# Two-layer block: linear scan, expert FFN, attention and quantised FFN

A Trainium2 kernel in raw Bass, and a series of changes to it. Each change is traced through the code, then its result is given.

A prologue loads the constants, runs the state scan for all four sequences at once on VectorE, stores it to `h_all`, and quantises and transposes the three FFN weights. Each engine then runs its own `Fori` over the four sequences: SP moves data, PE multiplies and transposes through the eight banks of `PS`, ScalarE evacuates banks and evaluates Exp, Relu and Silu, VectorE does norms, routing, maxima and quantisation, and Pool moves the row maxima into `Qs`. Many SBUF regions serve several phases under different names, such as `XT` and `MT`, or `R`, `OT` and `Ql`. Order between engines comes from semaphores: each `Flow` counts a fixed number `per` of increments per trip, and a wait in trip `b` asks for `b * per + n`.

## The inputs

The reference program's inputs, by name, type and shape:

~~~text
L0_attn_x: float32 [4, 1024, 256]
L0_attn_A: float32 [16]
L0_attn_W_b: float32 [16, 256]
L0_attn_b_b: float32 [16]
L0_attn_W_c: float32 [256, 16]
L0_attn_b_c: float32 [256]
L0_attn_D: float32 [256]
L0_attn_W_t: float32 [1, 256]
L0_attn_b_t: float32 [1]
L0_attn_W_o: float32 [256, 256]
L0_attn_b_o: float32 [256]
L0_ffn_Wg: float32 [256, 8]
L0_ffn_W1: float32 [8, 256, 512]
L0_ffn_b1: float32 [8, 512]
L0_ffn_W2: float32 [8, 512, 256]
L0_ffn_b2: float32 [8, 256]
L1_attn_ln_w: float32 [256]
L1_attn_ln_b: float32 [256]
L1_attn_W_qkv: float32 [256, 768]
L1_attn_b_qkv: float32 [768]
L1_attn_W_proj: float32 [256, 256]
L1_attn_b_proj: float32 [256]
L1_ffn_w_gate: float32 [704, 256]
L1_ffn_w_up: float32 [704, 256]
L1_ffn_w_down: float32 [256, 704]
~~~

## The kernel

This version passes the check below.

~~~python
from contextlib import ExitStack
import numpy as np
import concourse.bass as bass
from concourse import mybir
F32 = mybir.dt.float32
F32R = mybir.dt.float32r
U32 = mybir.dt.uint32
ALU = mybir.AluOpType
ACT = mybir.ActivationFunctionType
AX = mybir.AxisListType
P = 128
B, S, D = 4, 1024, 256
N = 16
TT = S // P
DC = D // P
HALF = 512
NH = S // HALF
E, HID = 8, 512
HC = HID // P
HEADS, DH = 16, 16
G = 4
NG = HEADS // G
CH = P // DH
KT = S // P
STACK = 4 * DH
KROWS = STACK + 2
I = 704
IH = I // 2
BLK = 16
IC = (I + P - 1) // P
WP = 88
WT = I // WP
LN_EPS = 1e-5
STEP = float(2 ** 22 + 16)
BIG = 3.0e38
class Flow:
    def __init__(self, sem, per):
        self.sem, self.per, self.seen = sem, per, 0
    def inc(self, ins, times=1, by=1):
        ins.then_inc(self.sem, by)
        self.seen += times * by
    def wait(self, eng, b, n):
        eng.wait_ge(self.sem, b * self.per + n)
def transformer(nc, xT, state_cols, WtT, WbT, Wc4, WoT, Dv, bo, sel, Wg, W1, b1, W2, b2, rev,
                lnw_d, lnb_d, Wqkv, bqkv_d, Wproj, bproj, w_gate, w_up, w_down, ident_d, out):
    ctx = ExitStack()
    with ctx:
        def sb(name, shape, dt=F32):
            return ctx.enter_context(nc.sbuf_tensor(name, shape, dt))
        def sem(name):
            return ctx.enter_context(nc.semaphore(name))
        ident = sb("ident", [P, P])
        ones_row = sb("ones_row", [1, P])
        Gm = sb("Gm", [P, DC, D])
        Hm = sb("Hm", [32, D])
        wg_sb = sb("wg_sb", [P, DC, E])
        b1_sb = sb("b1_sb", [P, E * HC])
        b2_sb = sb("b2_sb", [E, D])
        rev_sb = sb("rev_sb", [P, TT, E])
        lnw = sb("lnw", [P, DC])
        lnb = sb("lnb", [P, DC])
        wqkv = sb("wqkv", [P, DC, 3 * D])
        bqkv = sb("bqkv", [P, 3 * DC])
        wproj = sb("wproj", [P, DC, D])
        bproj_sb = sb("bproj_sb", [1, D])
        wgT = sb("wgT", [P, DC, I])
        wuT = sb("wuT", [P, DC, I])
        wdT = sb("wdT", [P, IC, D])
        X = sb("X", [P, TT, D])
        XT = sb("XT", [P, DC, S])
        st = sb("st", [P, TT, 6])
        mv = sb("mv", [P, TT, 2])
        ve = sb("ve", [P, TT])
        lnv = sb("lnv", [P, TT])
        y0 = sb("y0", [P, TT])
        yt = sb("yt", [P, TT])
        rstd = sb("rstd", [P, TT])
        rt = sb("rt", [P, 8, TT, E])
        r1 = sb("r1", [P, 8, TT])
        Sc = sb("Sc", [P, TT, E])
        Qs = sb("Qs", [KROWS, 2, G, S], F32R)
        Ks = sb("Ks", [KROWS, 2, G, S], F32R)
        Qh = sb("Qh", [P, DC, S], F32R)
        Kh = sb("Kh", [P, DC, S], F32R)
        Ql1 = sb("Ql1", [P, S])
        Kl1 = sb("Kl1", [P, S])
        V = sb("V", [P, KT, HEADS, 32])
        Pb = sb("Pb", [P, 2, G, HALF])
        OT = sb("OT", [P, NG, S])
        MX = sb("MX", [P, TT, G, 2])
        NM = sb("NM", [P, TT, G])
        NMs = sb("NMs", [P, TT, G, 2], F32R)
        MR = sb("MR", [2 * G, S], F32R)
        zr = sb("zr", [2, 2, 256])
        rc = sb("rc", [P, HEADS])
        R = OT[:, 0:2, :].rearrange("p g s -> p (g s)").rearrange("p (t d) -> p t d", t=TT)
        Vf = V[:, :, :, :].rearrange("p k h c -> p (k h c)")
        OTf = OT[:, :, :].rearrange("p g s -> p (g s)")
        Pf = [Pb[:, k, :, :].rearrange("p g n -> p (g n)") for k in range(2)]
        R2 = Vf[:, 0:TT * D].rearrange("p (t d) -> p t d", t=TT)
        W1r = [Pb[:, k, 0:2, :] for k in range(2)]
        W2r = [Pf[k][:, 2 * HALF:].rearrange("p (c d) -> p c d", d=D) for k in range(2)]
        HTb = [OTf[:, 2 * S:].rearrange("p (c n) -> p c n", n=HALF), Vf[:, 0:2 * S].rearrange("p (c n) -> p c n", n=HALF)]
        ST = Vf[0:E, 2 * S:3 * S]
        hst = Vf[0:32, 2 * S:3 * S]
        Ql = [OT[:, 3, :], Ql1[:, :]]
        Kl = [OT[:, 2, :], Kl1[:, :]]
        QX = Pb[:, 0, 0, :]
        ON = [Pb[:, k, 0, 0:D] for k in range(2)]
        MT = XT
        XQ = Pf[0]
        XW = Pf[1]
        SGb, Hb, qn_h, qm_h, HQ = (OTf[:, k * I:(k + 1) * I] for k in range(5))
        HT = Pf[1][:, 0:IC * P].rearrange("p (c n) -> p c n", c=IC)
        qmx = sb("qmx", [P, TT * D // BLK])
        qsc = sb("qsc", [P, TT * D // BLK])
        qin = sb("qin", [P, TT * D // BLK])
        PS = ctx.enter_context(nc.psum_tensor("PS", [P, 8, HALF], F32))
        def h_dram(name, shape):
            return nc.dram_tensor(name, shape, F32, kind="Internal").ap()
        h_all = h_dram("h_all", [B * 32, S])
        s_const = sem("s_const")
        s_pro = sem("s_pro")
        s_proA = sem("s_proA")
        s_proT = sem("s_proT")
        s_hst = sem("s_hst")
        s_wq = sem("s_wq")
        s_wtr = sem("s_wtr")
        s_wev = sem("s_wev")
        s_one = sem("s_one")
        GS = 16 * (8 * G + 1)
        UN = TT * G * 2
        flows = dict(
            xin=16 * 2, l0=TT, rcp=TT, ve=5, rs=10, xn=TT * 5, trp=4 * 2 + 4, xt=4 * 2 + 4,
            lg=1, dd=1, ee=1, sc=1, stp=1, stv=1, b2p=TT,
            wld0=E * 16, wld1=E * 16, hp=E * 8, hv=4 + E * 8, yp=E * TT, yv=(E + 1) * TT,
            qkp=8, qka=8, qkv=8, vp=TT, vv=TT, stk0=2 * GS, stk1=2 * GS, mrow=16 * G * NG,
            ap=UN * NG, mx=UN * NG, nms=NG, mtp=NG * 2, mtv=NG * 2,
            bp=32 * NG, ex=32 * NG, pv=16 * NG, ov=2 * NG,
            op=TT, on=TT, mp=TT, mt=TT, pr=TT, rr=TT,
            xq=1, gup=TT, sg=TT, hh=TT, hq=TT, htp=TT, htv=TT, dp=TT, dr=TT,
            outd=16, chain=0,
        )
        F = {k: Flow(sem("f_" + k), v) for k, v in flows.items()}
        CHAIN = 159
        F["chain"].per = CHAIN
        spare = {k: sem("s_held_" + k) for k in ("sp", "pool", "act", "dve")}
        def hold(eng, name):
            eng.sem_inc(spare[name], 1)
        block = ctx.enter_context(nc.Block())
        xT_all = Qh[:, :, :].bitcast(F32)
        hh_sb = OTf[:, 0:S]
        aa = OTf[:, 2 * S + HALF:3 * S + HALF]
        bu = Vf[:, 3 * S:4 * S]
        wt_sb = Vf[:, 0:64].rearrange("p (c n) -> p c n", c=DC)
        wb_sb = Vf[:, 64:128].rearrange("p (c n) -> p c n", c=DC)
        wc_sb = Vf[:, 128:192].rearrange("p (c n) -> p c n", c=DC)
        wo_sb = Vf[:, 192:192 + 2 * D].rearrange("p (c n) -> p c n", c=DC)
        cols = sb("cols", [P, 7])
        bo_sb = sb("bo_sb", [1, D])
        sel_sb = sb("sel_sb", [1, 32])
        WN = [Pf[0][0:WP, :].rearrange("p (t k) -> p t k", t=WT),
              Pf[1][0:WP, :].rearrange("p (t k) -> p t k", t=WT),
              OTf[:, S:S + DC * I].rearrange("p (t k) -> p t k", t=DC)]
        WQ1 = Vf[:, S:3 * S]
        WQ2 = XT[:, :, :].rearrange("p c s -> p (c s)")
        turns = []
        for w, wT in enumerate((wgT, wuT)):
            for c in range(DC):
                for a in range(2):
                    turns.append(([(0, P, q * WP, WN[w][:, 4 * a + q, c * P:(c + 1) * P], WP) for q in range(4)],
                                  wT[:, c, a * IH:(a + 1) * IH], P, IH))
        for c in range(IC):
            k = min(P, I - c * P)
            turns.append(([(0, k, q * P, WN[2][:, q, c * P:c * P + k], P) for q in range(DC)], wdT[0:k, c, :], k, D))
        N_CONST = 16 * 22
        PRO_END = 130
        @block.sync
        def _(sp):
            def load(dst, src):
                sp.dma_start(dst, src).then_inc(s_const, 16)
            load(wt_sb, WtT.rearrange("(c p) n -> p c n", p=P))
            load(wb_sb, WbT.rearrange("(c p) n -> p c n", p=P))
            load(wc_sb, Wc4.rearrange("(c p) n -> p c n", p=P))
            load(wo_sb, WoT.rearrange("(c p) n -> p c n", p=P))
            load(cols[:, 0:4], state_cols)
            load(cols[:, 4:6], Dv)
            load(bo_sb[:, :], bo)
            load(sel_sb[:, :], sel)
            load(ident[:, :], ident_d)
            load(wg_sb[:, :, :], Wg.rearrange("(c p) n -> p c n", p=P))
            load(b1_sb[:, :], b1)
            load(b2_sb[:, :], b2)
            load(rev_sb[:, :, :], rev.rearrange("p (t e) -> p t e", t=TT))
            load(lnw[:, :], lnw_d)
            load(lnb[:, :], lnb_d)
            load(wqkv[:, :, :], Wqkv.rearrange("(c p) n -> p c n", p=P))
            load(bqkv[:, :], bqkv_d)
            load(wproj[:, :, :], Wproj.rearrange("(c p) n -> p c n", p=P))
            load(bproj_sb[:, :], bproj)
            load(WN[0], w_gate.rearrange("(t p) k -> p t k", p=WP))
            load(WN[1], w_up.rearrange("(t p) k -> p t k", p=WP))
            load(WN[2], w_down.rearrange("(t p) k -> p t k", p=P))
            for b in range(B):
                if b:
                    sp.wait_ge(s_proT, 1 + 2 * b)
                sp.dma_start(xT_all, xT.rearrange("(c p) s -> p c s", p=P)[:, :, b * S:(b + 1) * S]
                             ).then_inc(s_wq, 16)
            sp.wait_ge(s_one, 2)
            for k in range(2):
                for j in range(G):
                    for h in range(S // 256):
                        sp.dma_start(Ks[STACK:KROWS, k, j, h * 256:(h + 1) * 256].bitcast(F32), zr[:, 1, :]
                                     ).then_inc(s_one, 16)
            sp.wait_ge(s_pro, 100)
            sp.dma_start(h_all, hh_sb).then_inc(s_hst, 16)
            sp.wait_ge(s_hst, 16)
            sp.wait_ge(s_wev, len(turns))
            with sp.Fori(0, B) as b:
                f = F["xin"]
                f.inc(sp.dma_start(XT[:, :, :], xT.rearrange("(c p) s -> p c s", p=P)[:, :, bass.ds(b * S, S)]), by=16)
                f.inc(sp.dma_start(hst, h_all[bass.ds(b * 32, 32), :]), by=16)
                for e in range(E):
                    k = e % 2
                    if e >= 2:
                        F["yp"].wait(sp, b, (e - 1) * TT)
                    F[f"wld{k}"].inc(sp.dma_start(W1r[k], W1[e].rearrange("(c p) n -> p c n", p=P)), by=16)
                    F[f"wld{k}"].inc(sp.dma_start(W2r[k], W2[e].rearrange("(c p) n -> p c n", p=P)), by=16)
                F["qkv"].wait(sp, b, 8)
                for g in range(NG):
                    k = g % 2
                    if g >= 2:
                        F["pv"].wait(sp, b, 16 * (g - 1))
                    for j in range(G):
                        h = G * g + j
                        c, r = h // CH, (h % CH) * DH
                        qh, kh = Qh[r:r + DH, c, :].bitcast(F32), Kh[r:r + DH, c, :].bitcast(F32)
                        ql, kl = Ql[c][r:r + DH, :], Kl[c][r:r + DH, :]
                        for row, (qp, kp) in enumerate(((qh, kh), (ql, kh), (qh, kl), (ql, kl))):
                            for dst, src in ((Qs, qp), (Ks, kp)):
                                F[f"stk{k}"].inc(sp.dma_start(dst[row * DH:(row + 1) * DH, k, j, :].bitcast(F32), src), by=16)
                    F[f"stk{k}"].inc(sp.dma_start(
                        Qs[STACK:KROWS, k, :, :].rearrange("p g (h n) -> p (g h) n", n=256).bitcast(F32),
                        zr[:, 0:1, :].to_broadcast([2, G * S // 256, 256])), by=16)
                F["dr"].wait(sp, b, TT)
                F["xn"].wait(sp, b, 5 * TT)
                F["outd"].inc(sp.dma_start(out.rearrange("(n p) d -> p n d", p=P)[:, bass.ds(b * TT, TT), :],
                                           X[:, :, :]), by=16)
                F["outd"].wait(sp, b, 16)
                hold(sp, "sp")
        @block.gpsimd
        def _(pool):
            pool.memset(zr[:, 0, :], 0.0).then_inc(s_one, 1)
            pool.memset(zr[:, 1, :], 1.0).then_inc(s_one, 1)
            with pool.Fori(0, B) as b:
                for g in range(NG):
                    F["mtv"].wait(pool, b, 2 * g + 2)
                    F["ap"].wait(pool, b, UN * (g + 1))
                    hold(pool, "pool")
                    for j in range(G):
                        F["mrow"].inc(pool.dma_start(Qs[STACK:KROWS, g % 2, j, :].bitcast(F32), MR[2 * j:2 * j + 2, :].bitcast(F32)), by=16)
            pool.wait_ge(s_one, 2 + 16 * 2 * G * (S // 256))
        @block.scalar
        def _(act):
            act.preload_act_table_set("natural_log_exp_and_others")
            act.wait_ge(s_const, N_CONST)
            act.wait_ge(s_proT, 1 + 2 * B)
            act.wait_ge(s_pro, 2)
            act.activation(aa.rearrange('p (h n) -> p h n', h=NH), PS[:, 0:2, :], ACT.Exp, scale=-1.0, bias=cols[:, 6:7]).then_inc(s_proA, 1)
            act.activation(bu.rearrange('p (h n) -> p h n', h=NH), PS[:, 2:4, :], ACT.Identity, bias=cols[:, 2:3]).then_inc(s_proA, 1)
            act.wait_ge(s_pro, 90)
            act.activation(aa[:, :], aa[:, :], ACT.Exp, scale=cols[:, 0:1]).then_inc(s_proA, 1)
            for n, (_, dst, rows, width) in enumerate(turns):
                act.wait_ge(s_wtr, n + 1)
                act.activation(dst, PS[0:rows, n % 2, 0:width], ACT.Copy).then_inc(s_wev, 1)
            def evac_o(n):
                g, qh = n // 2, n % 2
                F["pv"].wait(act, b, 16 * g + KT * (qh + 1))
                F["ov"].inc(act.activation(OT[:, g, qh * HALF:(qh + 1) * HALF], PS[:, 6 + qh, :], ACT.Copy))
            with act.Fori(0, B) as b:
                def ln_root(i):
                    F["ve"].wait(act, b, i + 1)
                    F["rs"].inc(act.activation(lnv[:, :], ve[:, :], ACT.Ln))
                    F["rs"].wait(act, b, 2 * i + 1)
                    F["rs"].inc(act.activation(y0[:, :], lnv[:, :], ACT.Exp, scale=-0.5))
                def turned(base, scale=None):
                    for u in range(4):
                        c, th = u // 2, u % 2
                        F["trp"].wait(act, b, base + u + 1)
                        dst = XT[:, c, th * HALF:(th + 1) * HALF]
                        if scale is None:
                            ins = act.activation(dst, PS[:, u, :], ACT.Copy)
                        else:
                            ins = act.activation(dst, PS[:, u, :], ACT.Identity, scale=lnw[:, c:c + 1],
                                                 bias=lnb[:, c:c + 1])
                        F["xt"].inc(ins)
                for t in range(TT):
                    F["l0"].wait(act, b, t + 1)
                    F["rcp"].inc(act.activation(R[:, t, :], PS[:, t % 4, 0:D], ACT.Copy))
                ln_root(0)
                turned(0)
                F["dd"].wait(act, b, 1)
                F["ee"].inc(act.activation(r1[:, 5, :], r1[:, 4, :], ACT.Exp))
                F["stp"].wait(act, b, 1)
                F["stv"].inc(act.activation(ST, PS[0:E, 4:6, :], ACT.Copy))
                act.sem_inc(F["hv"].sem, 4)
                F["hv"].seen += 4
                with act.Fori(0, E) as e:
                    for u in range(8):
                        hf, hc = u // HC, u % HC
                        act.wait_ge(F["hp"].sem, b * F["hp"].per + e * 8 + (u + 1))
                        hold(act, "act")
                        F["hv"].inc(act.activation(HTb[hf][:, hc, :], PS[:, u % 4, :], ACT.Relu,
                                                   bias=b1_sb[:, bass.ds(e * HC + hc, 1)]),
                                    times=E)
                ln_root(1)
                ln_root(2)
                turned(4, scale=True)
                for u in range(8):
                    F["qkp"].wait(act, b, u + 1)
                    c, th = (u % 4) // 2, u % 2
                    dst = (Qh if u < 4 else Kh)[:, c, th * HALF:(th + 1) * HALF]
                    F["qka"].inc(act.activation(dst, PS[:, u % 4, :], ACT.Identity,
                                                bias=bqkv[:, (u // 4) * DC + c:(u // 4) * DC + c + 1]))
                for t in range(TT):
                    F["vp"].wait(act, b, t + 1)
                    F["vv"].inc(act.activation(V[:, t, :, 0:DH], PS[:, 4 + t % 2, 0:D].rearrange("p (h d) -> p h d", d=DH),
                                               ACT.Copy))
                for g in range(NG):
                    for s in range(16):
                        for pr in range(2):
                            n = 32 * g + 2 * s + pr
                            F["bp"].wait(act, b, n + 1)
                            if n >= 4:
                                F["pv"].wait(act, b, (n - 4) // 2 + 1)
                            F["ex"].inc(act.activation(Pb[:, s % 2, 2 * pr:2 * pr + 2, :],
                                                       PS[:, 2 * pr:2 * pr + 2, :], ACT.Exp, scale=0.25))
                        m = 16 * g + s
                        if s in (1,) and g > 0:
                            evac_o(2 * g - 1)
                        if s == 9:
                            evac_o(2 * g)
                evac_o(2 * NG - 1)
                for t in range(TT):
                    F["mp"].wait(act, b, t + 1)
                    for c in range(DC):
                        ins = act.activation(MT[:, c, t * P:(t + 1) * P], PS[:, 4 + t % 2, c * P:(c + 1) * P],
                                             ACT.Identity, bias=bqkv[:, 2 * DC + c:2 * DC + c + 1])
                    F["mt"].inc(ins)
                ln_root(3)
                turned(8)
                act.preload_act_table_set("silu_and_others")
                def silu(t):
                    F["gup"].wait(act, b, t + 1)
                    if t:
                        F["hh"].wait(act, b, t)
                    F["sg"].inc(act.activation(SGb.rearrange("p (a n) -> p a n", a=2), PS[:, 0:2, 0:IH], ACT.Silu))
                silu(0)
                for t in range(TT):
                    if t + 1 < TT:
                        silu(t + 1)
                    F["htp"].wait(act, b, t + 1)
                    if t:
                        F["dp"].wait(act, b, t)
                    act.activation(HT[:, 0:4, :], PS[:, 4, :].rearrange("p (c n) -> p c n", c=4), ACT.Copy)
                    act.activation(HT[:, 4, :], PS[:, 5, 0:P], ACT.Copy)
                    F["htv"].inc(act.activation(HT[0:I - 5 * P, 5, :], PS[0:I - 5 * P, 5, P:2 * P], ACT.Copy))
                act.preload_act_table_set("natural_log_exp_and_others")
                ln_root(4)
        @block.tensor
        def _(pe):
            pe.wait_ge(s_const, N_CONST)
            for c in range(DC):
                pe.matmul(PS[0:32, 7, 0:D], wc_sb[:, c, :], wo_sb[:, c, :], start=(c == 0), stop=False)
            pe.matmul(PS[0:32, 7, 0:D], sel_sb[:, :], bo_sb[:, :], start=False, stop=True).then_inc(s_proT, 1)
            for b in range(B):
                pe.wait_ge(s_wq, 16 * (b + 1))
                for m, w in enumerate((wt_sb, wb_sb)):
                    for h in range(NH):
                        for c in range(DC):
                            ins = pe.matmul(PS[32 * b:32 * b + 32, 2 * m + h, :], w[:, c, :],
                                            xT_all[:, c, h * HALF:(h + 1) * HALF], start=(c == 0), stop=(c == DC - 1))
                    ins.then_inc(s_proT, 1)
            pe.wait_ge(s_pro, PRO_END)
            for n, (blocks, _, _, _) in enumerate(turns):
                if n >= 2:
                    pe.wait_ge(s_wev, n - 1)
                for p0, p1, at, src, k in blocks:
                    ins = pe.transpose(PS[p0:p1, n % 2, at:at + k], src, ident[0:k, 0:k])
                ins.then_inc(s_wtr, 1)
            with pe.Fori(0, B) as b:
                def turn(src, base, wait):
                    for u in range(4):
                        c, th = u // 2, u % 2
                        for q in range(4):
                            t = 4 * th + q
                            if c == 0 and wait is not None:
                                F["xn"].wait(pe, b, wait + t + 1)
                            ins = pe.transpose(PS[:, u, q * P:(q + 1) * P], src[:, t, c * P:(c + 1) * P], ident[:, :])
                        F["trp"].inc(ins)
                F["xin"].wait(pe, b, 32)
                for t in range(TT):
                    if t >= 4:
                        F["rcp"].wait(pe, b, t - 3)
                    o = PS[:, t % 4, 0:D]
                    for c in range(DC):
                        pe.matmul(o, XT[:, c, t * P:(t + 1) * P], Gm[:, c, :], start=(c == 0), stop=False)
                    F["l0"].inc(pe.matmul(o, hst[:, t * P:(t + 1) * P], Hm[:, :], start=False, stop=True))
                turn(X, 0, 0)
                F["xt"].wait(pe, b, 4)
                for t in range(TT):
                    for c in range(DC):
                        ins = pe.matmul(PS[:, 7, t * E:(t + 1) * E], XT[:, c, t * P:(t + 1) * P], wg_sb[:, c, :],
                                        start=(c == 0), stop=(c == DC - 1))
                F["lg"].inc(ins)
                F["sc"].wait(pe, b, 1)
                for t in range(TT):
                    ins = pe.transpose(PS[0:E, 4 + t // 4, (t % 4) * P:(t % 4 + 1) * P], Sc[:, t, :], ident[:, :])
                F["stp"].inc(ins)
                F["stv"].wait(pe, b, 1)
                for t in range(TT):
                    if t >= 2:
                        F["yv"].wait(pe, b, t - 1)
                    F["b2p"].inc(pe.matmul(PS[:, 6 + t % 2, 0:D], ST[:, t * P:(t + 1) * P], b2_sb[:, :],
                                           start=True, stop=True))
                with pe.Fori(0, E // 2) as j:
                    for k in range(2):
                        pe.wait_ge(F[f"wld{k}"].sem, b * F["wld0"].per + (j * 32 + 32))
                        for u in range(8):
                            hf, hc = u // HC, u % HC
                            pe.wait_ge(F["hv"].sem, b * F["hv"].per + (j * 16 + (k * 8 + u + 1)))
                            for c in range(DC):
                                ins = pe.matmul(PS[:, u % 4, :], W1r[k][:, c, hc * P:(hc + 1) * P],
                                                XT[:, c, hf * HALF:(hf + 1) * HALF], start=(c == 0), stop=(c == DC - 1))
                            F["hp"].inc(ins, times=E // 2)
                        for t in range(TT):
                            pe.wait_ge(F["hv"].sem, b * F["hv"].per + (j * 16 + (k * 8 + 4 + (4 if t < 4 else 8))))
                            pe.wait_ge(F["yv"].sem, b * F["yv"].per + (j * 16 + (TT + k * 8 + t - 3)))
                            for hc in range(HC):
                                ins = pe.matmul(PS[:, 4 + t % 4, 0:D], HTb[t // 4][:, hc, (t % 4) * P:(t % 4 + 1) * P],
                                                W2r[k][:, hc, :], start=(hc == 0), stop=(hc == HC - 1))
                            F["yp"].inc(ins, times=E // 2)
                turn(R, 4, 2 * TT)
                F["xt"].wait(pe, b, 8)
                for u in range(8):
                    c, th = (u % 4) // 2, u % 2
                    if u >= 4:
                        F["qkv"].wait(pe, b, u - 3)
                    for kc in range(DC):
                        ins = pe.matmul(PS[:, u % 4, :], wqkv[:, kc, (u // 4) * D + c * P:(u // 4) * D + (c + 1) * P],
                                        XT[:, kc, th * HALF:(th + 1) * HALF], start=(kc == 0), stop=(kc == DC - 1))
                    F["qkp"].inc(ins)
                for t in range(TT):
                    if t >= 2:
                        F["vv"].wait(pe, b, t - 1)
                    for kc in range(DC):
                        ins = pe.matmul(PS[:, 4 + t % 2, 0:D], XT[:, kc, t * P:(t + 1) * P], wqkv[:, kc, 2 * D:3 * D],
                                        start=(kc == 0), stop=(kc == DC - 1))
                    F["vp"].inc(ins)
                def score_max(g, u):
                    j, r = u // (2 * TT), u % (2 * TT)
                    t, kh = r // 2, r % 2
                    if u == 0:
                        F[f"stk{g % 2}"].wait(pe, b, (g // 2 + 1) * GS)
                        if g == 0:
                            F["vv"].wait(pe, b, TT)
                        else:
                            F["mtv"].wait(pe, b, 2 * g)
                    n = UN * g + u
                    if u >= 2:
                        F["mx"].wait(pe, b, n - 1)
                    F["ap"].inc(pe.matmul(PS[:, 4 + u % 2, :], Qs[:, g % 2, j, t * P:(t + 1) * P],
                                          Ks[:, g % 2, j, kh * HALF:(kh + 1) * HALF], start=True, stop=True))
                def turn_max(g):
                    F["nms"].wait(pe, b, g + 1)
                    for th in range(NH):
                        for q in range(4):
                            t = 4 * th + q
                            ins = pe.transpose(PS[0:2 * G, 4 + th, q * P:(q + 1) * P],
                                               NMs[:, t, :, :].rearrange("p g a -> p (g a)").bitcast(F32), ident[:, :])
                        F["mtp"].inc(ins)
                def weigh(g, s):
                    qh, kt = s // KT, s % KT
                    bank = 6 + qh
                    if kt == 0 and g > 0:
                        F["ov"].wait(pe, b, 2 * (g - 1) + qh + 1)
                    F["ex"].wait(pe, b, 32 * g + 2 * s + 2)
                    for j in range(G):
                        ins = pe.matmul(PS[32 * j:32 * j + 32, bank, :], V[:, kt, G * g + j, :], Pb[:, s % 2, j, :],
                                        start=(kt == 0), stop=(kt == KT - 1), skip_group_check=True)
                    F["pv"].inc(ins)
                for u in range(UN):
                    score_max(0, u)
                turn_max(0)
                for g in range(NG):
                    F["mrow"].wait(pe, b, 16 * G * (g + 1))
                    un = 0
                    for s in range(16):
                        qh, kt = s // KT, s % KT
                        for pr in range(2):
                            n = 32 * g + 2 * s + pr
                            if n >= 2:
                                F["ex"].wait(pe, b, n - 1)
                            for a in range(2):
                                j = 2 * pr + a
                                ins = pe.matmul(PS[:, j, :], Ks[:, g % 2, j, kt * P:(kt + 1) * P],
                                                Qs[:, g % 2, j, qh * HALF:(qh + 1) * HALF], start=True, stop=True)
                            F["bp"].inc(ins)
                            if g + 1 < NG and s >= 4:
                                for _ in range(4 - pr):
                                    if un < UN:
                                        score_max(g + 1, un)
                                        un += 1
                                        if un == UN:
                                            turn_late = s
                        if g + 1 < NG and un == UN and s == turn_late + 1:
                            turn_max(g + 1)
                        if s:
                            weigh(g, s - 1)
                    weigh(g, 15)
                F["ov"].wait(pe, b, 2 * NG)
                def heads_turn(t):
                    if t >= 2:
                        F["on"].wait(pe, b, t - 1)
                    for g in range(NG):
                        ins = pe.transpose(PS[:, t % 2, g * P:(g + 1) * P], OT[:, g, t * P:(t + 1) * P], ident[:, :])
                    F["op"].inc(ins)
                heads_turn(0)
                for t in range(TT):
                    if t + 1 < TT:
                        heads_turn(t + 1)
                    F["on"].wait(pe, b, t + 1)
                    if t >= 2:
                        F["mt"].wait(pe, b, t - 1)
                    for c in range(DC):
                        ins = pe.transpose(PS[:, 4 + t % 2, c * P:(c + 1) * P], ON[t % 2][:, c * P:(c + 1) * P], ident[:, :])
                    F["mp"].inc(ins)
                    F["mt"].wait(pe, b, t + 1)
                    if t >= 2:
                        F["rr"].wait(pe, b, t - 1)
                    o = PS[:, 2 + t % 2, 0:D]
                    for c in range(DC):
                        pe.matmul(o, MT[:, c, t * P:(t + 1) * P], wproj[:, c, :], start=(c == 0), stop=False)
                    F["pr"].inc(pe.matmul(o, ones_row[:, :], bproj_sb[:, :], start=False, stop=True))
                F["xq"].wait(pe, b, 1)
                XQv = XQ.rearrange("p (t d) -> p t d", t=TT)
                turn(XQv, 8, None)
                F["xt"].wait(pe, b, 12)
                def gate_up(t):
                    if t:
                        F["hh"].wait(pe, b, t)
                    for w, wT in enumerate((wgT, wuT)):
                        for a in range(2):
                            for c in range(DC):
                                ins = pe.matmul(PS[:, 2 * w + a, 0:IH], XT[:, c, t * P:(t + 1) * P],
                                                wT[:, c, a * IH:(a + 1) * IH], start=(c == 0), stop=(c == DC - 1))
                    F["gup"].inc(ins)
                gate_up(0)
                for t in range(TT):
                    if t + 1 < TT:
                        gate_up(t + 1)
                    F["hq"].wait(pe, b, t + 1)
                    if t:
                        F["htv"].wait(pe, b, t)
                    for c in range(IC):
                        k = min(P, I - c * P)
                        ins = pe.transpose(PS[0:k, 4 + c // 4, (c % 4) * P:(c % 4 + 1) * P], HQ[:, c * P:c * P + k], ident[:, :])
                    F["htp"].inc(ins)
                    F["htv"].wait(pe, b, t + 1)
                    if t >= 2:
                        F["dr"].wait(pe, b, t - 1)
                    for c in range(IC):
                        k = min(P, I - c * P)
                        ins = pe.matmul(PS[:, 6 + t % 2, 0:D], HT[0:k, c, :], wdT[0:k, c, :],
                                        start=(c == 0), stop=(c == IC - 1))
                    F["dp"].inc(ins)
        @block.vector
        def _(dve):
            cnt = [0]
            def pro(ins):
                cnt[0] += 1
                ins.then_inc(s_pro, 1)
                dve.wait_ge(s_pro, cnt[0])
            def pad_to(n):
                assert cnt[0] <= n, cnt
                if cnt[0] < n:
                    dve.sem_inc(s_pro, n - cnt[0])
                    cnt[0] = n
            dve.wait_ge(s_const, N_CONST)
            pro(dve.memset(ones_row[:, :], 1.0))
            pro(dve.tensor_scalar(cols[:, 6:7], cols[:, 1:2], -1.0, None, ALU.mult))
            for c in range(DC):
                pro(dve.tensor_scalar(Gm[:, c, :], wo_sb[:, c, :], cols[:, 4 + c:5 + c], None, ALU.mult))
                pro(dve.tensor_tensor(Gm[:, c, c * P:(c + 1) * P], Gm[:, c, c * P:(c + 1) * P], ident[:, :], ALU.add))
            dve.wait_ge(s_proT, 1)
            pro(dve.tensor_copy(Hm[:, :], PS[0:32, 7, 0:D]))
            dve.wait_ge(s_proA, 1)
            pro(dve.tensor_scalar(aa[:, :], aa[:, :], 1.0, None, ALU.add))
            pro(dve.reciprocal(aa[:, :], aa[:, :]))
            pro(dve.tensor_scalar(aa[:, :], aa[:, :], 0.99, 0.01, ALU.mult, ALU.add))
            pad_to(90)
            dve.wait_ge(s_proA, 3)
            pro(dve.tensor_tensor_scan(hh_sb, aa[:, :], bu[:, :], cols[:, 3:4], ALU.mult, ALU.add))
            pad_to(100)
            def quant(src, parts, n, dst, xn, m):
                nb = n // BLK
                v3 = lambda t: t.rearrange("p (k w) -> p k w", w=BLK)
                bc = lambda t: t[0:parts, 0:nb].unsqueeze(2).to_broadcast([parts, nb, BLK])
                yield dve.tensor_reduce(qmx[0:parts, 0:nb], v3(src), AX.X, ALU.max, apply_absolute_value=True)
                yield dve.tensor_scalar(qsc[0:parts, 0:nb], qmx[0:parts, 0:nb], 1.0 / 6.0, 1e-12, ALU.mult, ALU.max)
                yield dve.tensor_scalar(qmx[0:parts, 0:nb], qsc[0:parts, 0:nb], 1.0 + 2.0 ** -22, None, ALU.mult)
                yield dve.reciprocal(qin[0:parts, 0:nb], qmx[0:parts, 0:nb])
                yield dve.tensor_tensor(v3(xn), v3(src), bc(qin), ALU.mult)
                yield dve.tensor_scalar(m.bitcast(U32), xn.bitcast(U32), 0x7FFFFFFF, None, ALU.bitwise_and)
                yield dve.tensor_scalar(m, m, 1.0, STEP, ALU.max, ALU.mult)
                yield dve.tensor_tensor(xn, xn, m, ALU.add)
                yield dve.tensor_tensor(xn, xn, m, ALU.subtract)
                yield dve.tensor_tensor(v3(dst), v3(xn), bc(qsc), ALU.mult)
            dve.wait_ge(s_hst, 16)
            for w in range(3):
                parts, n = (WP, WT * D) if w < 2 else (P, DC * I)
                flat = WN[w].rearrange("p t k -> p (t k)")
                for ins in quant(flat, parts, n, flat, WQ1[0:parts, 0:n], WQ2[0:parts, 0:n]):
                    pro(ins)
            pad_to(PRO_END)
            with dve.Fori(0, B) as b:
                links = [0]
                def link(ins):
                    links[0] += 1
                    F["chain"].inc(ins)
                    F["chain"].wait(dve, b, links[0])
                def layer_norm(i, src, dst, ready):
                    for t in range(TT):
                        if ready:
                            ready(t)
                        ins = dve.bn_stats(st[:, t, :], src[:, t, :])
                        if t % 4 == 3:
                            link(ins)
                            hold(dve, "dve")
                            for q in range(t - 3, t + 1):
                                ins = dve.bn_aggr(mv[:, q, :], st[:, q, :])
                    link(ins)
                    F["ve"].inc(dve.tensor_scalar(ve[:, :], mv[:, :, 1], LN_EPS, None, ALU.add))
                    F["rs"].wait(dve, b, 2 * i + 2)
                    link(dve.tensor_tensor(yt[:, :], y0[:, :], y0[:, :], ALU.mult))
                    link(dve.tensor_tensor(yt[:, :], yt[:, :], ve[:, :], ALU.mult))
                    link(dve.tensor_scalar(yt[:, :], yt[:, :], -0.5, 1.5, ALU.mult, ALU.add))
                    link(dve.tensor_tensor(rstd[:, :], yt[:, :], y0[:, :], ALU.mult))
                    for t in range(TT):
                        F["xn"].inc(dve.tensor_scalar(dst[:, t, :], src[:, t, :], mv[:, t, 0:1], rstd[:, t:t + 1],
                                                      ALU.subtract, ALU.mult))
                layer_norm(0, R, X, lambda t: F["rcp"].wait(dve, b, t + 1))
                a = lambda k: rt[:, k, :, :]
                one = lambda k: r1[:, k, :]
                bc = lambda k: r1[:, k, :].unsqueeze(2).to_broadcast([P, TT, E])
                F["lg"].wait(dve, b, 1)
                link(dve.tensor_copy(a(0), PS[:, 7, 0:TT * E].rearrange("p (t e) -> p t e", t=TT)))
                for k in range(2):
                    L = a(0) if k == 0 else a(3)
                    link(dve.tensor_reduce(one(k), L, AX.X, ALU.max))
                    link(dve.tensor_tensor(a(1), L, bc(k), ALU.is_equal))
                    link(dve.tensor_tensor(a(1), a(1), rev_sb[:, :, :], ALU.mult))
                    link(dve.tensor_reduce(one(2 + k), a(1), AX.X, ALU.max))
                    link(dve.tensor_tensor(a(4 + k), a(1), bc(2 + k), ALU.is_equal))
                    if k == 0:
                        link(dve.tensor_scalar(a(2), a(4), -BIG, None, ALU.mult))
                        link(dve.tensor_tensor(a(3), a(0), a(2), ALU.add))
                F["dd"].inc(dve.tensor_tensor(one(4), one(1), one(0), ALU.subtract))
                F["ee"].wait(dve, b, 1)
                link(dve.tensor_scalar(one(6), one(5), 1.0, None, ALU.add))
                link(dve.reciprocal(one(6), one(6)))
                link(dve.tensor_tensor(one(7), one(5), one(6), ALU.mult))
                link(dve.tensor_tensor(a(4), a(4), bc(6), ALU.mult))
                link(dve.tensor_tensor(a(5), a(5), bc(7), ALU.mult))
                F["sc"].inc(dve.tensor_tensor(Sc[:, :, :], a(4), a(5), ALU.add))
                for t in range(TT):
                    F["b2p"].wait(dve, b, t + 1)
                    F["yv"].inc(dve.tensor_tensor(R[:, t, :], PS[:, 6 + t % 2, 0:D], X[:, t, :], ALU.add))
                F["yv"].wait(dve, b, TT)
                hold(dve, "dve")
                with dve.Fori(0, E) as e:
                    for t in range(TT):
                        dve.wait_ge(F["yp"].sem, b * F["yp"].per + e * TT + (t + 1))
                        F["yv"].inc(dve.scalar_tensor_tensor(
                            R[:, t, :], PS[:, 4 + t % 4, 0:D],
                            Sc[:, t, bass.ds(e, 1)], R[:, t, :], ALU.mult, ALU.add), times=E)
                    dve.wait_ge(F["yv"].sem, b * F["yv"].per + (e * TT + 2 * TT))
                layer_norm(1, R, X, None)
                layer_norm(2, X, R, lambda t: F["xn"].wait(dve, b, TT + t + 1))
                link(dve.memset(V[:, :, :, DH:32], 1.0))
                for u in range(8):
                    c, th = (u % 4) // 2, u % 2
                    F["qka"].wait(dve, b, u + 1)
                    hi, lo = ((Qh, Ql) if u < 4 else (Kh, Kl))
                    link(dve.tensor_scalar(QX, PS[:, u % 4, :], bqkv[:, (u // 4) * DC + c:(u // 4) * DC + c + 1],
                                           None, ALU.add))
                    sl = slice(th * HALF, (th + 1) * HALF)
                    F["qkv"].inc(dve.tensor_tensor(lo[c][:, sl], QX, hi[:, c, sl].bitcast(F32), ALU.subtract))
                    F["qkv"].wait(dve, b, u + 1)
                for g in range(NG):
                    for u in range(UN):
                        j, r = u // (2 * TT), u % (2 * TT)
                        t, kh = r // 2, r % 2
                        F["ap"].wait(dve, b, UN * g + u + 1)
                        F["mx"].inc(dve.tensor_reduce(MX[:, t, j, kh:kh + 1], PS[:, 4 + u % 2, :], AX.X, ALU.max))
                    F["mx"].wait(dve, b, UN * (g + 1))
                    link(dve.tensor_reduce(NM[:, :, :], MX[:, :, :, :], AX.X, ALU.max, negate=True))
                    link(dve.tensor_copy(NMs[:, :, :, 0], NM[:, :, :]))
                    F["nms"].inc(dve.tensor_tensor(NMs[:, :, :, 1], NM[:, :, :], NMs[:, :, :, 0].bitcast(F32), ALU.subtract))
                    for th in range(NH):
                        F["mtp"].wait(dve, b, 2 * g + th + 1)
                        if g and th == 0:
                            F["mrow"].wait(dve, b, 16 * G * g)
                        F["mtv"].inc(dve.tensor_copy(MR[:, th * HALF:(th + 1) * HALF], PS[0:2 * G, 4 + th, :]))
                def proj_add(t):
                    F["pr"].wait(dve, b, t + 1)
                    F["rr"].inc(dve.scalar_tensor_tensor(R2[:, t, :], X[:, t, :], 2.0, PS[:, 2 + t % 2, 0:D],
                                                         ALU.mult, ALU.add))
                def ffn_add(t):
                    F["dp"].wait(dve, b, t + 1)
                    F["dr"].inc(dve.tensor_tensor(R2[:, t, :], PS[:, 6 + t % 2, 0:D], X[:, t, :], ALU.add))
                for t in range(TT):
                    F["op"].wait(dve, b, t + 1)
                    heads = PS[:, t % 2, :].rearrange("p (h c) -> p h c", c=32)
                    if t:
                        F["on"].wait(dve, b, t)
                    link(dve.reciprocal(rc[:, :], heads[:, :, DH]))
                    if t >= 2:
                        F["mp"].wait(dve, b, t - 1)
                    F["on"].inc(dve.tensor_tensor(ON[t % 2].rearrange("p (h d) -> p h d", d=DH), heads[:, :, 0:DH],
                                                  rc[:, :].unsqueeze(2).to_broadcast([P, HEADS, DH]), ALU.mult))
                    if t:
                        proj_add(t - 1)
                proj_add(TT - 1)
                F["rr"].wait(dve, b, TT)
                layer_norm(3, R2, X, None)
                F["xn"].wait(dve, b, 4 * TT)
                Xf = X[:, :, :].rearrange("p t d -> p (t d)")
                n = TT * D
                for q, ins in enumerate(quant(Xf, P, n, XQ, XW, XQ)):
                    if q < 9:
                        link(ins)
                    else:
                        F["xq"].inc(ins)
                for t in range(TT):
                    F["sg"].wait(dve, b, t + 1)
                    F["hh"].inc(dve.tensor_tensor(Hb.rearrange("p (a n) -> p a n", a=2), PS[:, 2:4, 0:IH],
                                                  SGb.rearrange("p (a n) -> p a n", a=2), ALU.mult))
                    F["hh"].wait(dve, b, t + 1)
                    for q, ins in enumerate(quant(Hb, P, I, HQ, qn_h, qm_h)):
                        if q < 9:
                            link(ins)
                            if q == 8 and t:
                                F["htp"].wait(dve, b, t)
                        else:
                            F["hq"].inc(ins)
                    if t:
                        ffn_add(t - 1)
                ffn_add(TT - 1)
                F["dr"].wait(dve, b, TT)
                layer_norm(4, R2, X, None)
                print("links", links[0])
        for k, f in F.items():
            if f.seen != f.per:
                print("flow", k, f.seen, f.per)
def kernel(L0_attn_x, L0_attn_A, L0_attn_W_b, L0_attn_b_b, L0_attn_W_c, L0_attn_b_c, L0_attn_D, L0_attn_W_t,
           L0_attn_b_t, L0_attn_W_o, L0_attn_b_o, L0_ffn_Wg, L0_ffn_W1, L0_ffn_b1, L0_ffn_W2, L0_ffn_b2,
           L1_attn_ln_w, L1_attn_ln_b, L1_attn_W_qkv, L1_attn_b_qkv, L1_attn_W_proj, L1_attn_b_proj,
           L1_ffn_w_gate, L1_ffn_w_up, L1_ffn_w_down):
    import concourse.bacc as bacc
    from concourse.bass_utils import run_bass_kernel_spmd
    f = lambda a: np.asarray(a)
    chunks = lambda a: f(a).reshape(-1, P).T
    zeros = lambda *s: np.zeros(s, np.float32)
    pad = lambda a: np.tile(np.concatenate([np.broadcast_to(f(a), (N,)), zeros(N)]), B)
    first = np.tile(np.concatenate([zeros(N), np.ones(N, np.float32)]), B)
    arrays = dict(
        xT=f(L0_attn_x).reshape(B * S, D).T,
        state_cols=np.stack([pad(L0_attn_A), pad(L0_attn_b_t), pad(L0_attn_b_b), first], 1),
        WtT=np.repeat(f(L0_attn_W_t).T, 32, 1),
        WbT=np.concatenate([f(L0_attn_W_b).T, zeros(D, N)], 1),
        Wc4=np.concatenate([f(L0_attn_W_c), f(L0_attn_b_c)[:, None], zeros(D, N - 1)], 1),
        WoT=f(L0_attn_W_o).T,
        Dv=chunks(L0_attn_D),
        bo=f(L0_attn_b_o)[None],
        sel=np.eye(32, dtype=np.float32)[N:N + 1],
        Wg=f(L0_ffn_Wg),
        W1=f(L0_ffn_W1),
        b1=chunks(L0_ffn_b1),
        W2=f(L0_ffn_W2),
        b2=f(L0_ffn_b2),
        rev=np.tile(np.arange(E, 0, -1, dtype=np.float32), (P, TT)),
        lnw_d=chunks(L1_attn_ln_w),
        lnb_d=chunks(L1_attn_ln_b),
        Wqkv=f(L1_attn_W_qkv),
        bqkv_d=chunks(L1_attn_b_qkv),
        Wproj=f(L1_attn_W_proj),
        bproj=f(L1_attn_b_proj)[None],
        w_gate=f(L1_ffn_w_gate),
        w_up=f(L1_ffn_w_up),
        w_down=f(L1_ffn_w_down),
        ident_d=np.eye(P, dtype=np.float32),
    )
    arrays = {k: np.ascontiguousarray(v) for k, v in arrays.items()}
    nc = bacc.Bacc("TRN2", target_bir_lowering=False, num_devices=1)
    handles = {k: nc.dram_tensor(k, v.shape, F32, kind="ExternalInput").ap() for k, v in arrays.items()}
    out = nc.dram_tensor("out", (B * S, D), F32, kind="ExternalOutput").ap()
    transformer(nc, out=out, **handles)
    r = run_bass_kernel_spmd(nc, [arrays], core_ids=[0])
    return r.results[0]["out"].reshape(B, S, D)
~~~

## The check

Each version is built for the chip and then run in the instruction-level simulator with its race detector on. The run must end, and the outputs must be finite and agree with the reference within bounds. A version can fail by a data race (a PSUM bank conflict among them), a semaphore race, a deadlock, NaN or inf, wrong values, a read of memory that it has not written, or a refusal by the build. The simulator fills memory that was never written with NaN and refuses most reads of bytes that still belong to an earlier tile.

## Change 1, to the kernel above

~~~diff
--- before.py
+++ after.py
@@ -23,7 +23,8 @@
 CH = P // DH
 KT = S // P
 STACK = 4 * DH
-KROWS = STACK + 2
+MROWS = STACK + 2
+KROWS = 96
 I = 704
 IH = I // 2
 BLK = 16
@@ -206,11 +207,11 @@
                     sp.wait_ge(s_proT, 1 + 2 * b)
                 sp.dma_start(xT_all, xT.rearrange("(c p) s -> p c s", p=P)[:, :, b * S:(b + 1) * S]
                              ).then_inc(s_wq, 16)
-            sp.wait_ge(s_one, 2)
+            sp.wait_ge(s_one, 4)
             for k in range(2):
                 for j in range(G):
                     for h in range(S // 256):
-                        sp.dma_start(Ks[STACK:KROWS, k, j, h * 256:(h + 1) * 256].bitcast(F32), zr[:, 1, :]
+                        sp.dma_start(Ks[STACK:MROWS, k, j, h * 256:(h + 1) * 256].bitcast(F32), zr[:, 1, :]
                                      ).then_inc(s_one, 16)
             sp.wait_ge(s_pro, 100)
             sp.dma_start(h_all, hh_sb).then_inc(s_hst, 16)
@@ -240,7 +241,7 @@
                             for dst, src in ((Qs, qp), (Ks, kp)):
                                 F[f"stk{k}"].inc(sp.dma_start(dst[row * DH:(row + 1) * DH, k, j, :].bitcast(F32), src), by=16)
                     F[f"stk{k}"].inc(sp.dma_start(
-                        Qs[STACK:KROWS, k, :, :].rearrange("p g (h n) -> p (g h) n", n=256).bitcast(F32),
+                        Qs[STACK:MROWS, k, :, :].rearrange("p g (h n) -> p (g h) n", n=256).bitcast(F32),
                         zr[:, 0:1, :].to_broadcast([2, G * S // 256, 256])), by=16)
                 F["dr"].wait(sp, b, TT)
                 F["xn"].wait(sp, b, 5 * TT)
@@ -252,14 +253,16 @@
         def _(pool):
             pool.memset(zr[:, 0, :], 0.0).then_inc(s_one, 1)
             pool.memset(zr[:, 1, :], 1.0).then_inc(s_one, 1)
+            for t in (Qs, Ks):
+                pool.memset(t[STACK:KROWS, :, :, :].rearrange("p k g s -> p (k g s)").bitcast(F32), 0.0).then_inc(s_one, 1)
             with pool.Fori(0, B) as b:
                 for g in range(NG):
                     F["mtv"].wait(pool, b, 2 * g + 2)
                     F["ap"].wait(pool, b, UN * (g + 1))
                     hold(pool, "pool")
                     for j in range(G):
-                        F["mrow"].inc(pool.dma_start(Qs[STACK:KROWS, g % 2, j, :].bitcast(F32), MR[2 * j:2 * j + 2, :].bitcast(F32)), by=16)
-            pool.wait_ge(s_one, 2 + 16 * 2 * G * (S // 256))
+                        F["mrow"].inc(pool.dma_start(Qs[STACK:MROWS, g % 2, j, :].bitcast(F32), MR[2 * j:2 * j + 2, :].bitcast(F32)), by=16)
+            pool.wait_ge(s_one, 4 + 16 * 2 * G * (S // 256))
         @block.scalar
         def _(act):
             act.preload_act_table_set("natural_log_exp_and_others")
~~~

The change pads `Qs` and `Ks` to 96 rows, zeroes rows 64 to 95 with two Pool memsets counted on `s_one`, and keeps the DMAs on the first 66 rows. Two things are to be checked: whether every DMA into rows `STACK:MROWS` lands after the memset of those rows, and whether rows `MROWS:KROWS` are zero in both buffers at every score matmul.

Pool issues four memsets in order: the two of `zr`, then rows 64 to 95 of `Qs` and of `Ks`, each adding 1 to `s_one`. The 32 DMAs of ones, which add 16 each, are issued behind `sp.wait_ge(s_one, 4)`, so nothing but the memsets can supply that 4. SP's ones for `Ks` and its in-loop zeros for `Qs` both stand behind this wait. Pool's DMAs from `MR` wait for `ap`, which PE raises only after `stk0` or `stk1` has counted DMAs issued behind the same wait. Every such DMA follows its memset. The closing count, 4 + 16 * 32 = 516, equals all the increments.

Rows 66 to 95 have one writer in each tensor, the memset, which spans both buffers and all four heads. The stacking DMAs end at row 63 and all others are cut to `STACK:MROWS`. The first `score_max` waits for 528 counts on `stk0`, which come after SP's wait. The 30 added rows therefore contribute 0 * 0 to every score.

Verdict: it passes the check.

Result: the version passed the check.

## Change 2, to the kernel above

~~~diff
--- before.py
+++ after.py
@@ -252,6 +252,8 @@
         def _(pool):
             pool.memset(zr[:, 0, :], 0.0).then_inc(s_one, 1)
             pool.memset(zr[:, 1, :], 1.0).then_inc(s_one, 1)
+            for t in (Qs, Ks):
+                pool.memset(t[STACK:KROWS, :, :, :].rearrange("p k g s -> p (k g s)").bitcast(F32), 0.0).then_inc(s_one, 1)
             with pool.Fori(0, B) as b:
                 for g in range(NG):
                     F["mtv"].wait(pool, b, 2 * g + 2)
~~~

The change adds two Pool memsets that zero rows `STACK:KROWS` of `Qs` and `Ks`, each adding one to `s_one`. Two things are to be checked: whether `sp.wait_ge(s_one, 2)` orders the memset of `Ks` before the DMAs that write ones there, and whether Pool's closing wait on `s_one` is met only when all those DMAs have landed.

Pool's program order is `zr[:, 0, :]`, `zr[:, 1, :]`, `Qs`, `Ks`, and each memset adds 1 to `s_one`. SP still waits with `sp.wait_ge(s_one, 2)`. The two `zr` memsets supply that count, so SP may go on while the memset of `Ks` rows 64 and 65, 8192 columns wide, is unfinished or not yet begun. SP's earlier waits are on `s_proT`, which PE raises, and say nothing of Pool. The next thing SP issues is a DMA of ones into `Ks[STACK:KROWS, k, j, ...]`, the same two rows. Two writers of the same bytes have no order between them, and a late memset would leave zeros where the ones belong.

The closing wait asks for 2 + 16 * 32 = 514, while the increments now total 4 + 512 = 516. It can be met with two of the DMAs' increments outstanding, so it no longer proves that all have landed. That second fault lies behind Pool's four trips. The unordered write of `Ks` is met first, at SP's first DMA of ones.

Verdict: it fails with a data race.

Result: the version failed with a data race.

~~~text
RaceCondition: Single-core race (core 0)
WRITE(Ks) without proper synchronization with prior op WRITE(Ks) which is Pool instruction #8, but this WRITE is only synchronized with Pool instructions through #6. The current op is SDMA packets on HWDGE queue of SP (qSPDynamicHW) engines 0,1 (#26 on engine 0).
Prior Instruction I-334 :  PL Memset out=[dt.float32@Ks_set+524288:[[8192, 2], [1, 8192]]] mode=Const constant=0  update:S[s_one]++1
Current Instruction I-82 :  SP DMACopy wait:S[s_one]>=2 out=[dt.float32@Ks_set+524288:[[8192, 2], [1, 256]]] in=[dt.float32@zr_set+256:[[512, 2], [1, 256]]] queue=qSPDynamicHW mode=Copy oob_is_err=True cce_op=AluOpType.bypass single_packet=False ant_dge_precooked=False  update:S[s_one]+=16
~~~

## Change 3, on top of change 1

~~~diff
--- before.py
+++ after.py
@@ -509,8 +509,8 @@
                                 ins = pe.matmul(PS[:, j, :], Ks[:, g % 2, j, kt * P:(kt + 1) * P],
                                                 Qs[:, g % 2, j, qh * HALF:(qh + 1) * HALF], start=True, stop=True)
                             F["bp"].inc(ins)
-                            if g + 1 < NG and s >= 4:
-                                for _ in range(4 - pr):
+                            if g + 1 < NG and (g == 0 or s >= 3):
+                                for _ in range((2 + pr) if g == 0 else 3):
                                     if un < UN:
                                         score_max(g + 1, un)
                                         un += 1
~~~

The change reschedules the next group's `score_max` calls among the current group's steps, starting at step 0 for group 0 and step 3 for later groups. Two things are to be checked: whether the waits on `stk0`, `stk1` and `mtv` protect the earlier reads of `Qs` and writes of banks 4 and 5, and whether `un` reaches `UN` early enough for `turn_max(g + 1)` to be issued.

For target group h, `score_max(h, 0)` waits for the group's 528 counts on its `stk` semaphore and for `mtv` at 2h. SP refills a buffer for h = 2 or 3 only after `pv` reaches 16(h - 1). PE has issued all those matmuls before group h - 1 starts, and matmuls complete in program order (the Trainium skill, "TensorE: Matmul & The Clock Gate"), so group h - 2's reads of `Qs` are over. SP's DMAs for group 1 have no `pv` wait, so starting at step 0 closes no circle. `mtv` at 2h means DVE has copied both transposes out of banks 4 and 5. From `u` = 2 the `mx` wait frees the bank that tile `u - 2` used.

`UN` is 64. Group 0 makes 2 + 3 = 5 calls per step: 60 by step 11, the last four in step 12, and `turn_max(1)` in step 13. Groups 1 and 2 make 6 per step from step 3: 60 by step 12, the rest in step 13, and `turn_max` in step 14. Both steps precede the end of the 16.

Verdict: it passes the check.

Result: the version passed the check.
